# A change to a kernel

A Trainium2 kernel in Tile. Each change is traced through the code before it is run; then its result is given, and at the end why.

## The inputs

From the reference program:

~~~python
kernel_name = 'mk_xattn_ffn_d1_seqx_r2_36c7b2'
~~~

The reference program's inputs, by name, type and shape:

~~~text
x: float32 [32, 100, 512]
ctx_1024: float32 [32, 722, 512]
L0_xattn_WQ: float32 [512, 512]
L0_xattn_WK: float32 [512, 512]
L0_xattn_WV: float32 [512, 512]
L0_xattn_Wfc: float32 [512, 512]
L0_xattn_bfc: float32 [512]
L0_ffn_gate_w: float32 [16, 512]
L0_ffn_Wg: float32 [16, 1024, 512]
L0_ffn_Wu: float32 [16, 1024, 512]
L0_ffn_Wd: float32 [16, 512, 1024]
L0_ffn_Ws_g: float32 [1024, 512]
L0_ffn_Ws_u: float32 [1024, 512]
L0_ffn_Ws_d: float32 [512, 1024]
~~~

## The kernel

This version passes the check below. Parts that the changes do not touch are left out, as marked.

~~~python
from contextlib import ExitStack, nullcontext
import concourse.bass as bass
import concourse.tile as tile
from concourse import mybir
from concourse._compat import with_exitstack
F32 = mybir.dt.float32
FR = mybir.dt.float32r
U32 = mybir.dt.uint32
AF = mybir.ActivationFunctionType
ALU = mybir.AluOpType
AX = mybir.AxisListType
PSUM = bass.MemoryType.PSUM
B, S, D, H, DK = 32, 100, 512, 16, 32
T = B * S
NE, CAP, FF = 16, 12, 1024
NC4 = D // 128
NFC = FF // 128
# ... lines 18 to 24 stand in the diff
KS = 1
FC_AT = 9
BUF = dict(cr=4, raw=6, cx=8, x=5, v=2, kk=2, kt=3, vt=2, q=3, p=5, pt=5, y=2, pj=2, sc=1, tr=2)
GROUPS = [3, 2, 3, 3, 3, 3, 3, 3, 2]
GMAX = 384
NSLOT = B * CAP
NST = NSLOT // 128
# ... lines 32 to 34 left out
def f32(ap):
    return ap.bitcast(F32)
# ... lines 37 to 47 left out
def attention(tc, K, F):
    nc = tc.nc
    with ExitStack() as ctx, ExitStack() as kvctx:
        def pool(name, bufs, stack=ctx, **kw):
            return stack.enter_context(tc.tile_pool(name=name, bufs=bufs, **kw))
# ... lines 53 to 56 left out
        cst = pool("a_c", 1)
# ... lines 58 to 60 left out
        ptp = pool("a_pt", BUF["pt"])
        yp = pool("a_y", BUF["y"])
# ... lines 63 to 70 left out
        xnp = [pool("a_xn0", 1, kvctx, side="right"), xn1]
        scctx = ctx.enter_context(ExitStack())
        ps_kv = pool("a_kv", BUF["pj"], space=PSUM)
        ps_sc = pool("a_sc", BUF["sc"], scctx, space=PSUM, side="right")
        ps_ms = pool("a_ms", BUF["tr"], space=PSUM)
        mask = cst.tile([S, S], F32, name="mask")
        WH, WL = [], []
        for w, wpool in enumerate((wkp, wvp, wqp)):
            WH.append(wpool.tile([128, NC4, D], FR, name=f"wh{w}"))
            WL.append(wpool.tile([128, NC4, D], FR, name=f"wl{w}"))
        nsb = K.nsb
        def split(hi, lo, src, eng=None):
            nc.scalar.copy(hi, src)
            (eng or nc.vector).tensor_tensor(lo, src, f32(hi), ALU.subtract)
# ... lines 85 to 95 left out
        def split_wc(w, c, r, eng=None):
            cs = slice(c * 128, (c + 1) * 128)
            split(WH[w][:, :, cs], WL[w][:, :, cs], r.rearrange("p (d n) -> p d n", d=NC4), eng)
        cur = {}
        def ctx_load(j, d):
# ... lines 101 to 103 left out
            cur["cr", j, d] = cr
        def ctx_split(j, d, eng=nc.gpsimd):
            n = KVB[j] * 128
            cr = cur.pop(("cr", j, d))
            h = cxp.tile([128, KMAX], FR, name="cxh")
            l = cxp.tile([128, KMAX], FR, name="cxl")
            nc.scalar.copy(h[:, 0:n], cr[:, 0:n])
            eng.tensor_tensor(l[:, 0:n], cr[:, 0:n], f32(h[:, 0:n]), ALU.subtract)
# ... lines 112 to 120 stand in the diff
            cur["x", sb, b] = xt
        def x_stats(sb, b):
            st = stp.tile([S, 6], F32, name="bst")
            mv = stp.tile([S, 2], F32, name="mv")
            rs = stp.tile([S, 1], F32, name="rs")
            nc.vector.bn_stats(st, cur["x", sb, b])
            nc.vector.bn_aggr(mv, st)
            nc.gpsimd.tensor_scalar(rs, mv[:, 1:2], EPS, None, ALU.add)
            nc.gpsimd.tensor_tensor(rs, rs, K.nhalf[0:S, 0:1], ALU.pow)
            cur["mv", sb, b] = mv, rs
        def x_norm(sb, b):
# ... lines 132 to 140 stand in the diff
            cs = slice(b * S, (b + 1) * S)
            split(cur["xh", sb][:, :, cs], cur["xl", sb][:, :, cs], tp[:, :, 0:S])
        def vproj(j, i):
            ps = ps_kv.tile([128, D], F32, name="kv")
            cs = slice(i * 128, (i + 1) * 128)
            ch, cl = cur["ch", j], cur["cl", j]
            mm3(nc, ps, [((ch[d][:, cs], cl[d][:, cs]),
                          (WH[1][:, d, :], WL[1][:, d, :])) for d in range(NC4)],
                by_term=(j == 0))
            return ps
        def vkeep(j, i, ps):
            v = vtp.tile([128, D], F32, name="vt")
            nc.scalar.copy(v, ps)
            t0 = (KSTART[j] + i) * 128
            nc.sync.dma_start(K.vD[t0:t0 + 128, :], v)
        def kproj(j, c):
            n = KVB[j] * 128
            cs = slice(c * 128, (c + 1) * 128)
            ch, cl = cur["ch", j], cur["cl", j]
            pk = ps_kv.tile([128, D], F32, name="kv")
            mm3(nc, pk[:, 0:n], [((WH[0][:, d, cs], WL[0][:, d, cs]),
                                  (ch[d][:, 0:n], cl[d][:, 0:n])) for d in range(NC4)],
                by_term=(j == 0))
            return pk
        def kkeep(j, c, pk):
            t0, n = KSTART[j] * 128, KVB[j] * 128
            kk = kkp.tile([128, KMAX], F32, name="kk")
            nc.scalar.copy(kk[:, 0:n], pk[:, 0:n])
            nc.sync.dma_start(K.kD[:, c, t0:t0 + n], kk[:, 0:n])
        def kload(u):
            sb, c = divmod(u, NC4)
            kt = ktp.tile([128, SB], F32, name="kt")
            nc.sync.dma_start(kt, K.kD[:, c, sb * SB:(sb + 1) * SB])
            cur["k", u] = kt
        def vload(sb):
            v = vp.tile([S, 4, D], F32, name="v")
            nc.sync.dma_start(v, K.vD[sb * SB:(sb + 1) * SB, :].rearrange("(b s) d -> s b d", b=4))
            for b in range(4):
                cur["v", sb, b] = v[:, b, :]
        def qproj(u):
            sb, c = divmod(u, NC4)
            cs = slice(c * 128, (c + 1) * 128)
            nh, nl = cur["xh", sb], cur["xl", sb]
            pq = ps_kv.tile([128, D], F32, name="kv")
# ... lines 185 to 191 left out
        def scores(u):
            q, kt = cur["q", u], cur["k", u]
            sc = ps_sc.tile([S, 4, D], F32, name="sc")
            for b in range(4):
                cs = slice(b * S, (b + 1) * S)
                for h in range(4):
                    rows = slice(32 * h, 32 * h + 32)
                    nc.tensor.matmul(sc[:, h, cs], q[rows, cs], kt[rows, cs], start=True, stop=True)
            cur["sc", u] = sc
        def sm_max(u, hb):
# ... lines 202 to 204 left out
            for bb in range(2):
                b = hb * 2 + bb
                cs = slice(b * S, (b + 1) * S)
# ... lines 208 to 220 left out
        def sm_sum(u, hb):
            p, pv, mx = cur["p", u, hb]
            sm = stp.tile([S, 8], F32, name="sm")
# ... lines 224 to 226 left out
        def sm_mul(u, hb):
            pv, sm = cur["p", u, hb][1], cur["sm", u, hb]
            nc.gpsimd.tensor_tensor(pv, pv, sm[:, :, None].to_broadcast([S, 8, S]), ALU.mult)
        def p_turn(u, b):
            p = cur["p", u, b // 2][0]
            tp = ps_ms.tile([128, NC4, 128], F32, name="ms")
# ... lines 233 to 235 left out
        def p_keep(u, b):
            pt = ptp.tile([S, 4, S], F32, name="pt")
            nc.scalar.copy(pt, cur["tp", u, b][0:S, :, 0:S])
            cur["pt", u, b] = pt
        def values(u):
            sb, c = divmod(u, NC4)
            ys = ps_ms.tile([128, NC4, 128], F32, name="ms")
            for b in range(4):
                pt, v = cur["pt", u, b], cur["v", sb, b]
# ... lines 245 to 249 left out
        def y_keep(u):
            sb, c = divmod(u, NC4)
# ... lines 252 to 255 left out
        NU = nsb * NC4
        blocks = range(2, len(KVB))
        def prologue():
# ... lines 259 to 277 left out
            for b in range(2, 4):
                x_load(0, b)
# ... lines 280 to 289 left out
            x_stats(0, 0)
# ... lines 291 to 294 left out
            x_norm(0, 0)
            x_stats(0, 1)
            x_stats(0, 2)
            x_norm(0, 1)
            x_stats(0, 3)
            for d in range(NC4):
                ctx_split(1, d, nc.vector)
            x_norm(0, 2)
            x_norm(0, 3)
# ... lines 304 to 308 left out
            x_load(1, 0)
            vkeep(0, 1, p0)
            for c in range(NC4):
                kkeep(1, c, kproj(1, c))
                if c == 0:
                    for b in range(4):
                        x_turn(0, b)
                if c:
                    split_wc(2, c, wq[c], nc.gpsimd)
# ... lines 318 to 326 stand in the diff
                mine, a, back = u < NU, u - 1, u - 2
                a = a if a >= 0 else None
                back = back if back >= 0 else None
                j, ck = divmod(u - KS, NC4)
                j += 2
                kv = mine and j in blocks
                vv = kv and ck < KVB[j]
                jn, d = divmod(u + NC4 - KS, NC4)
                jn += 2
# ... lines 336 to 348 stand in the diff
                    fr = load_w(3, u - FC_AT)
                if u == FC_AT + NC4:
                    F.load_consts()
                if end == 0:
                    F.chunk_load()
                    F.chunk_load()
                if end == 1:
                    pr.add(0)
                    pr.stats(0)
                    pr.rsqrt(0)
                if end == 2:
                    pr.add(2)
                    pr.stats(2)
                    pr.rsqrt(1)
                    pr.store(0)
# ... lines 364 to 372 left out
                if end == 0:
                    pr.bias(0)
                if end == 1:
                    pr.bias(1)
# ... lines 377 to 381 left out
                    sm_exp(a, 0)
                if end == 0:
                    pr.split_y(0)
                if back is not None:
                    p_turn(back, 0)
# ... lines 387 to 394 stand in the diff
                    pr.norm(1)
                if a is not None:
                    sm_exp(a, 1)
                    sm_sum(a, 0)
                    sm_mul(a, 0)
                if kv:
# ... lines 401 to 405 left out
                if end == 2:
                    pr.turn(0)
                    pr.norm(2)
                if mine and c == 1:
                    vload(sb)
                if back is not None:
                    p_turn(back, 2)
# ... lines 413 to 423 stand in the diff
                    pr.bias(2, nc.vector)
                    pr.add(1)
                    pr.stats(1)
                if mine and jn in blocks:
                    ctx_split(jn, d)
                if FC_AT <= u < FC_AT + NC4:
                    F.fc_split(u - FC_AT, fr)
                if u == 0:
                    vkeep(1, 1, vproj(1, 1))
# ... lines 433 to 439 stand in the diff
                    pr.fc(2)
                if end == 2:
                    F.chunk_split(0, 1)
                    pr.turn(1)
                if back is not None:
                    values(back)
                if end == -1:
                    kvctx.close()
                    F.open_first()
                    pr = F.prep(0, lambda: ps_kv.tile([128, D], F32, name="kv"),
                                lambda: ps_ms.tile([128, NC4, 128], F32, name="ms"))
                    pr.load_y()
                    for i in range(pr.nt):
                        pr.load_x(i)
            last = NU - 1
            pr.store(1)
# ... lines 456 to 463 left out
            pr.turn(2)
            values(last - 1)
            for hb in range(2):
# ... lines 467 to 469 left out
                if hb == 0:
                    y_keep(last - 1)
                    pr.logits()
                    F.chunk_split(0, 2)
            pr.store(2)
# ... lines 475 to 478 left out
            pr.tokens()
# ... lines 480 to 485 left out
class FeedForward:
    def __init__(self, tc, K, top):
        self.tc, self.K, self.nc = tc, K, tc.nc
        self.starts = [sum(GROUPS[:g]) for g in range(len(GROUPS))]
        self.sw, self.raws, self.asked, self.nxt = {}, {}, 0, 0
        self.pend = self.late = None
        self.scat = {}
        def pool(name, bufs):
            return top.enter_context(tc.tile_pool(name=name, bufs=bufs, side="right"))
        wfp = pool("f_wf", 1)
# ... lines 496 to 502 stand in the diff
        self.stacks = [top.enter_context(ExitStack()) for _ in range(3)]
    def load_consts(self):
        nc, K, gw, gr = self.nc, self.K, self.gw, self.gr
        nc.sync.dma_start(self.bfc, K.bfc)
        nc.sync.dma_start(self.base, K.base)
        nc.sync.dma_start(gr, K.gwT)
        nc.gpsimd.memset(f32(gw), 0.0)
        nc.scalar.copy(gw[:, :, 0:NE], gr)
        nc.vector.tensor_tensor(gw[:, :, 32:32 + NE], gr, f32(gw[:, :, 0:NE]), ALU.subtract)
    def fc_split(self, d, r):
        nc = self.nc
        nc.scalar.copy(self.wfh[:, d, :], r)
        nc.vector.tensor_tensor(self.wfl[:, d, :], r, f32(self.wfh[:, d, :]), ALU.subtract)
    def pool(self, k, name, bufs, **kw):
        return self.stacks[k].enter_context(
            self.tc.tile_pool(name=name, bufs=bufs, reuse_waits="tile", **kw))
    def open_first(self):
# ... lines 520 to 526 stand in the diff
        self.xnp = pool("f_xn", FB["xn"])
        self.wp = [pool("f_w0", 1), pool("f_w1", 1)]
        self.xtp = [pool("f_xt0", 1)]
        self.gp = pool("f_g", FB["g"])
        self.hp = pool("f_h", FB["h"])
    def open_gu(self):
        self.ps_gu = self.pool(1, "f_gu", 3, space=PSUM, side="right")
    def open_rest(self):
        def pool(name, bufs, **kw):
            return self.pool(2, name, bufs, **kw)
        self.wp += [pool(f"f_w{f}", 1) for f in range(2, NFC)]
        self.xtp.append(pool("f_xt1", 1))
        self.cst = pool("f_c", 1)
        self.ps_m = pool("f_m", 2, space=PSUM)
        self.ps_dn = pool("f_dn", 3, space=PSUM)
    def xt_tiles(self):
        p = self.xtp[self.nxt % 2]
        self.nxt += 1
        return (p.tile([128, NC4, GMAX], FR, name="xh"), p.tile([128, NC4, GMAX], FR, name="xl"))
    def chunk_load(self):
        n = self.asked
        if n < NFC * (self.K.ne + 2):
            self.raws[n] = self.rawp.tile([128, 3 * D], F32, name="wraw")
            e = n // NFC % (self.K.ne + 1)
            self.nc.sync.dma_start(self.raws[n], self.K.wE[e, n % NFC])
            self.asked += 1
    def chunk_split(self, n, part=None):
        nc, f = self.nc, n % NFC
        if n not in self.sw:
            hl = self.wp[f].tile([128, 2, 3 * D], FR, name=f"whl{f}")
# ... lines 557 to 559 left out
        cs = slice(0, 3 * D) if part is None else slice(part * D, (part + 1) * D)
        nc.scalar.copy(h[:, cs], r[:, cs])
        nc.vector.tensor_tensor(l[:, cs], r[:, cs], f32(h[:, cs]), ALU.subtract)
        if part in (None, 2):
            self.chunk_load()
    def prep(self, g, pm=None, pt=None):
        if pm is None:
            pm = lambda: self.ps_m.tile([128, D], F32, name="m")
            pt = lambda: pm().rearrange("p (c t) -> p c t", c=NC4)
        return Prep(self, g, pm, pt)
# ... lines 570 to 581 left out
    def hidden(self, nt, pg, pu, wh, wl):
# ... lines 583 to 585 left out
        nc.vector.tensor_tensor(g[:, 0:t], g[:, 0:t], pu[:, 0:t], ALU.mult)
        hh = self.hp.tile([128, GMAX], FR, name="hh")
        hl = self.hp.tile([128, GMAX], FR, name="hl")
        nc.scalar.copy(hh[:, 0:t], g[:, 0:t])
        nc.vector.tensor_tensor(hl[:, 0:t], g[:, 0:t], f32(hh[:, 0:t]), ALU.subtract)
        return hh, hl, wh, wl
    def down(self):
        if not self.pend:
            return
        acc, f, nt, sink, (hh, hl, wh, wl) = self.pend
        self.pend = None
        for i in range(nt):
            cs = slice(i * 128, (i + 1) * 128)
            if f == 0:
                acc.append(self.ps_dn.tile([128, D], F32, name="dn"))
            mm3(self.nc, acc[i], [((hh[:, cs], hl[:, cs]), (wh[:, 2 * D:], wl[:, 2 * D:]))],
                first=(f == 0), last=(f == NFC - 1))
            if f == NFC - 1:
                sink(i, acc[i])
    def begin(self, ready):
        self.ready = {0: ready}
        xh, xl, x1s = ready
        self.started = self.gate_up_mm(0, xh, xl, GROUPS[0])
    def begun(self):
        self.started = self.hidden(GROUPS[0], *self.started)
    def job(self, e, xh, xl, nt, sink, mid, post):
        acc = []
        for f in range(NFC):
            if self.started:
                parts, self.started = self.started, None
            else:
                parts = self.gate_up(e * NFC + f, xh, xl, nt)
            for p in mid.get(f, []):
                p()
            self.down()
            self.pend = acc, f, nt, sink, parts
            for p in post.get(f, []):
                p()
    def run(self):
        self.open_rest()
# ... lines 626 to 642 stand in the diff
                        at(post, 1 + i, lambda i=i: q.store(i))
                        at(mid, 2 + i, lambda i=i: q.turn(i))
# ... lines 645 to 678 stand in the diff
                    at(post, f, lambda f=f: self.chunk_split(NFC + f - 1))
            xh, xl, x1s = self.ready.pop(g)
            self.job(0, xh, xl, GROUPS[g], self.shared_sink(self.starts[g], x1s), mid, post)
            if g + 1 < ng:
                self.ready[g + 1] = p.done()
        for e in range(self.K.ne):
            mid, post = {}, {}
# ... lines 686 to 692 stand in the diff
            for f in range(1, NFC):
                at(post, f, lambda f=f: self.chunk_split(NFC * (e + 2) + f - 1))
            xh, xl = self.xg
            self.job(e + 1, xh, xl, NST, self.expert_sink(e), mid, post)
        q, ne = self.late, self.K.ne
        xh, xl = self.xg
        self.job(ne + 1, xh, xl, q.nt, q.sink, {},
                 {0: [lambda: self.chunk_split(NFC * (ne + 2) - 1)], 5: [q.load_out]})
        self.down()
    def shared_sink(self, t0, x1s):
        def sink(i, ps):
            self.nc.vector.tensor_tensor(x1s[i], ps, x1s[i], ALU.add)
            self.nc.sync.dma_start(self.K.out[(t0 + i) * 128:(t0 + i + 1) * 128, :], x1s[i])
# ... lines 706 to 730 stand in the diff
            i = e * NST + j
            o = self.x1p.tile([128, D], F32, name="x1")
            nc.scalar.activation(o, ps, AF.Copy, scale=r.wsl[:, i:i + 1])
            ins = nc.gpsimd.indirect_dma_start(
                out=self.K.out, out_offset=bass.IndirectOffsetOnAxis(ap=r.isl[:, i:i + 1], axis=0),
                in_=o, in_offset=None, compute_op=ALU.add).ins
            for x in scat.get(e, []):
                tc.declare_no_dep(ins, x, reason="one expert's slots are different tokens")
            for x in scat.get(e - 1, []):
                tc.add_manual_dep(ins, x.name, mybir.DependencyInfo(
                    mybir.DependencyClass.Sync, mybir.DependencyReason.DATA))
            scat.setdefault(e, []).append(ins)
        return sink
class Prep:
# ... lines 745 to 751 stand in the diff
        self.yr = F.bigp.tile([128, NC4, GMAX], F32, name="big")
        F.nc.sync.dma_start(self.yr[:, :, 0:n],
                            F.K.yD[:, :, t0 * 128:t0 * 128 + n].rearrange("c p t -> p c t"))
    def split_y(self, i=None):
        nc, yr, n = self.F.nc, self.yr, self.nt * 128
        if not i:
            self.yh = self.F.yp.tile([128, NC4, GMAX], FR, name="yh")
            self.yl = self.F.yp.tile([128, NC4, GMAX], FR, name="yl")
        cs = slice(0, n) if i is None else slice(i * 128, (i + 1) * 128)
        nc.scalar.copy(self.yh[:, :, cs], yr[:, :, cs])
        nc.vector.tensor_tensor(self.yl[:, :, cs], yr[:, :, cs], f32(self.yh[:, :, cs]), ALU.subtract)
    def rows(self, i):
        return slice((self.t0 + i) * 128, (self.t0 + i + 1) * 128)
    def load_x(self, i):
        self.xb[i] = self.F.x1p.tile([128, D], F32, name="x1")
        self.F.nc.sync.dma_start(self.xb[i], self.F.K.x[self.rows(i), :])
    def bias(self, i, eng=None):
        (eng or self.F.nc.gpsimd).tensor_tensor(self.xb[i], self.xb[i], self.F.bfc, ALU.add)
    def fc(self, i):
        F, cs = self.F, slice(i * 128, (i + 1) * 128)
        self.ps[i] = self.pm()
        mm3(F.nc, self.ps[i], [((self.yh[:, d, cs], self.yl[:, d, cs]),
                                (F.wfh[:, d, :], F.wfl[:, d, :])) for d in range(NC4)])
    def add(self, i):
        self.F.nc.vector.tensor_tensor(self.xb[i], self.ps.pop(i), self.xb[i], ALU.add)
    def stats(self, i):
        F, nc = self.F, self.F.nc
        st = F.stp.tile([128, 6], F32, name="bst")
        mv = F.stp.tile([128, 2], F32, name="mv")
        nc.vector.bn_stats(st, self.xb[i])
        nc.vector.bn_aggr(mv, st)
        self.mv[i] = mv
    def rsqrt(self, i):
        F, nc = self.F, self.F.nc
        rs = F.stp.tile([128, 1], F32, name="rs")
        nc.gpsimd.tensor_scalar(rs, self.mv[i][:, 1:2], EPS, None, ALU.add)
        nc.gpsimd.tensor_tensor(rs, rs, F.K.nhalf[:, 0:1], ALU.pow)
        self.mv[i] = self.mv[i], rs
    def norm(self, i):
        F, nc = self.F, self.F.nc
        mv, rs = self.mv[i]
        xn = F.xnp.tile([128, D], F32, name="xn")
        nc.vector.tensor_scalar(xn, self.xb[i], mv[:, 0:1], rs, ALU.subtract, ALU.mult)
        self.xn[i] = xn
    def ln(self, i):
        self.add(i)
        self.stats(i)
        self.rsqrt(i)
        self.norm(i)
# ... lines 801 to 814 stand in the diff
        for t, xx in enumerate((self.xh, self.xl)):
# ... lines 816 to 822 stand in the diff
    def tokens(self):
        F, nc, nt, t0 = self.F, self.F.nc, self.nt, self.t0
        tk = self.pm()
        for i in range(nt):
            nc.tensor.transpose(tk[:, i * NE:(i + 1) * NE], self.lt[:, i * 128:(i + 1) * 128],
                                F.K.ident[0:NE, 0:NE])
        nc.vector.tensor_copy(F.LG[:, t0:t0 + nt, :],
                              tk[:, 0:nt * NE].rearrange("p (i e) -> p i e", e=NE))
    def done(self):
        return self.xh, self.xl, [self.xb[i] for i in range(self.nt)]
class Late(Prep):
# ... lines 834 to 845 stand in the diff
            super().bias(i)
    def store(self, i):
        super().store(i)
        self.F.nc.sync.dma_start(self.F.K.out[self.rows(i), :], self.xb[i])
    def turn(self, i):
        if i == 0:
            self.xh, self.xl = self.F.xt_tiles()
            self.F.nxt -= 1
        super().turn(i)
    def keep(self):
        n = self.nt * 128
        for k, t in enumerate((self.xh, self.xl)):
            self.F.nc.sync.dma_start(self.F.K.xT[k], f32(t[:, :, 0:n]))
    def load(self):
        F, n = self.F, self.nt * 128
        F.xg = F.xt_tiles()
        for k, t in enumerate(F.xg):
            F.nc.sync.dma_start(f32(t[:, :, 0:n]), F.K.xT[k])
    def load_out(self):
        F = self.F
        self.o = []
        for i in range(self.nt):
            o = F.x1p.tile([128, D], F32, name="x1")
            F.nc.sync.dma_start(o, F.K.out[self.rows(i), :])
            self.o.append(o)
    def sink(self, i, ps):
        F = self.F
        F.nc.vector.tensor_tensor(self.o[i], ps, self.o[i], ALU.add)
        F.nc.sync.dma_start(F.K.out[self.rows(i), :], self.o[i])
class Route:
    def __init__(self, F):
# ... lines 877 to 885 stand in the diff
        nc.vector.tensor_reduce(sm[:, 1], LG, AX.X, ALU.add)
        nc.vector.reciprocal(sm[:, 1], sm[:, 1])
        nc.vector.tensor_tensor(LG, LG, sm[:, 1, :, None].to_broadcast([128, NT, NE]), ALU.mult)
    def turn(self, b0, nb, store=False):
        F, nc = self.F, self.nc
        if self.so is None:
            self.so = F.bigp.tile([128, NC4, GMAX], F32, name="big").rearrange("p c t -> p (c t)")
            self.at = b0
        for t0 in range(b0, b0 + nb, 4):
            nt = min(4, b0 + nb - t0)
            o = (t0 - self.at) * 128
            tb = F.ps_m.tile([128, D], F32, name="m")
            for i in range(nt):
                nc.tensor.transpose(tb[0:NE, i * 128:(i + 1) * 128], F.LG[:, t0 + i, :], F.K.ident)
            nc.vector.tensor_copy(self.so[0:NE, o:o + nt * 128], tb[0:NE, 0:nt * 128])
        if store:
            n = b0 + nb - self.at
            nc.sync.dma_start(F.K.sD[:, self.at * 128:(self.at + n) * 128],
                              self.so[0:NE, 0:n * 128])
            self.so = None
    def load(self):
        F, nc = self.F, self.nc
        sc = F.bigp.tile([128, NC4, GMAX], F32, name="big")
# ... lines 909 to 916 stand in the diff
        nc.vector.max_index(i8[:, j, 0:8], v8[:, j, 0:8], sv[:, j, :])
        nc.vector.match_replace(s2[:, j, :], v8[:, j, 0:8], sv[:, j, :], -1.0)
        nc.vector.max(v8[:, j, 8:16], s2[:, j, :])
# ... lines 920 to 934 stand in the diff
        for t in range(2):
            nc.tensor.transpose(ps[:, t * n:(t + 1) * n], self.rr[:, t, :], F.K.ident[0:n, 0:n])
        self.wsl = F.cst.tile([128, n], F32, name="wsl")
# ... lines 938 to 943 stand in the diff
    K = Env()
    K.nsb, K.ne = NSB, NE
    K.x, K.ctxT, K.wA, K.wE, K.bfc, K.gwT, K.mask, K.base, K.out = \
        x, ctxT, wA, wE, bfc, gwT, mask, base, out
    dram = ctx.enter_context(tc.tile_pool(name="dram", bufs=1, space=bass.MemoryType.DRAM))
    K.kD = dram.tile([128, NC4, T], F32, name="kD")
    K.vD = dram.tile([T, D], F32, name="vD")
    K.yD = dram.tile([NC4, 128, T], F32, name="yD")
    K.xn = dram.tile([T, D], F32, name="xnD")
    K.xT = dram.tile([2, 128, NC4, GROUPS[-1] * 128], F32, name="xTD")
    K.sD = dram.tile([NE, T], F32, name="sD")
    K.rD = dram.tile([2, NE * NSLOT], F32, name="rD")
    top = ctx.enter_context(tc.tile_pool(name="top", bufs=1))
    K.ident = top.tile([128, 128], F32, name="ident")
    K.nhalf = top.tile([128, 4], F32, name="nhalf")
# ... lines 959 to 967 stand in the diff
    import concourse.bacc as bacc
    from concourse.bass_utils import run_bass_kernel_spmd
    g = {k: np.asarray(v) for k, v in inputs.items()}
    a, m = "L0_xattn_", "L0_ffn_"
    def kxm(w):
        return w.T.reshape(NC4, 128, -1).transpose(1, 0, 2)
# ... lines 974 to 980 stand in the diff
    wE = [chunks(g[m + "Ws_g"], g[m + "Ws_u"], g[m + "Ws_d"])]
    for e in range(NE):
        wE.append(chunks(g[m + "Wg"][e], g[m + "Wu"][e], g[m + "Wd"][e]))
    ctx = g["ctx_1024"][:, :S]
    rows = np.arange(128)[:, None] * 4 + np.arange(4)[None, :]
    arrays = {
        "x": g["x"].reshape(T, D),
        "ctxT": ctx.reshape(T, NC4, 128).transpose(1, 2, 0),
# ... lines 989 to 998 stand in the diff
    args = [nc.dram_tensor(k, list(v.shape), F32, kind="ExternalInput").ap() for k, v in arrays.items()]
    args.append(nc.dram_tensor("out_0_dram", [T, D], F32, kind="ExternalOutput").ap())
    with tile.TileContext(nc, **TCKW) as tc:
        tile_kernel(tc, *args)
    r = run_bass_kernel_spmd(nc, [arrays], core_ids=[0])
    return r.results[0]["out_0_dram"].reshape(B, S, D)
~~~

## The check

Each version is built for the chip and then run in the instruction-level simulator with its race detector on. The run must end, and the outputs must be finite and agree with the reference within bounds. A version can fail by a data race, a semaphore race, a deadlock, NaN or inf, wrong values, a read of memory that it has not written, or a refusal by the build. The simulator fills memory that was never written with NaN and refuses most reads of bytes that still belong to an earlier tile. Tile gives a tile its slot at its first write; tiles of one tag take their slots in the order in which the code first writes them, while other ready work may be reordered; a deadlock over slots is found when the kernel is built.

## Change 1, to the kernel above

~~~diff
--- before.py
+++ after.py
@@ -18,7 +18,7 @@
 NSB = 8
 SB = T // NSB
 TCKW = dict(schedule_with_timeline_sim=True)
-FB = dict(x1=6, xn=2, g=2, h=2)
+FB = dict(x1=6, xn=3, g=2, h=2)
 KVB = [2, 2, 3, 3, 3, 3, 3, 3, 3]
 KSTART = [sum(KVB[:j]) for j in range(len(KVB))]
 KMAX = 384
@@ -112,9 +112,6 @@
             cur.setdefault(("ch", j), []).append(h)
             cur.setdefault(("cl", j), []).append(l)
         def x_load(sb, b):
-            if b == 0:
-                cur["xh", sb] = xnp[sb % 2].tile([128, NC4, SB], FR, name="xnh")
-                cur["xl", sb] = xnp[sb % 2].tile([128, NC4, SB], FR, name="xnl")
             xt = xp.tile([S, D], F32, name="xt")
             r0 = (sb * 4 + b) * S
             nc.sync.dma_start(xt, K.x[r0:r0 + S, :])
@@ -132,9 +129,15 @@
             xt = cur["x", sb, b]
             mv, rs = cur["mv", sb, b]
             nc.vector.tensor_scalar(xt, xt, mv[:, 0:1], rs, ALU.subtract, ALU.mult)
-        def x_turn(sb, b):
+        def x_turn(sb, b, own=True):
+            if b == 0:
+                cur["xh", sb] = xnp[sb % 2].tile([128, NC4, SB], FR, name="xnh")
+                cur["xl", sb] = xnp[sb % 2].tile([128, NC4, SB], FR, name="xnl")
             xt = cur["x", sb, b]
-            tp = ps_ms.tile([128, NC4, 128], F32, name="ms")
+            if own:
+                tp = ps_ms.tile([128, NC4, 128], F32, name="ms")
+            else:
+                tp = ps_kv.tile([128, D], F32, name="kv").rearrange("p (c t) -> p c t", c=NC4)
             for dk in range(NC4):
                 nc.tensor.transpose(tp[:, dk, 0:S], xt[:, dk * 128:(dk + 1) * 128],
                                     K.ident[0:S, 0:S])
@@ -318,9 +321,12 @@
                     ctx_split(2, c - 1)
                 else:
                     kload(0)
+            x_load(1, 1)
             ctx_load(3, 0)
+            x_stats(1, 0)
             vkeep(1, 0, vproj(1, 0))
-        with tc.manual_schedule():
+            x_norm(1, 0)
+        with tc.manual_schedule(engines={mybir.EngineType.Pool}):
             prologue()
             for u in range(NU):
                 sb, c = divmod(u, NC4)
@@ -336,13 +342,14 @@
                 jl, dl = divmod(u + NC4 + 2 - KS, NC4)
                 jl += 2
                 xs = mine and sb + 1 < nsb
+                xn = divmod(u + 5, NC4) if u + 5 < NU else None
                 end = u - (NU - 3)
                 if mine:
                     if u > 0:
                         kload(u)
                     if jl in blocks and (jl, dl) != (3, 0):
                         ctx_load(jl, dl)
-                    sn, bn = divmod(u + 5, NC4)
+                    sn, bn = divmod(u + 6, NC4)
                     if sn < nsb:
                         x_load(sn, bn)
                 if FC_AT <= u < FC_AT + NC4:
@@ -387,8 +394,8 @@
                     p_turn(back, 1)
                     p_keep(back, 0)
                     p_keep(back, 1)
-                if xs:
-                    x_stats(sb + 1, c)
+                if xn:
+                    x_stats(*xn)
                 if end == 0:
                     pr.split_y(1)
                 if end == 2:
@@ -413,11 +420,11 @@
                     p_turn(back, 3)
                     p_keep(back, 2)
                     p_keep(back, 3)
-                if xs:
-                    x_norm(sb + 1, c)
                 if a is not None:
                     sm_sum(a, 1)
                     sm_mul(a, 1)
+                if xn:
+                    x_norm(*xn)
                 if end == 0:
                     pr.split_y(2)
                 if end == 1:
@@ -433,7 +440,7 @@
                 if vv:
                     vkeep(j, ck, vproj(j, ck))
                 if xs:
-                    x_turn(sb + 1, c)
+                    x_turn(sb + 1, c, vv)
                 if end == 0:
                     pr.fc(0)
                 if end == 1:
@@ -496,7 +503,7 @@
         self.wfh = wfp.tile([128, NC4, D], FR, name="wfh")
         self.wfl = wfp.tile([128, NC4, D], FR, name="wfl")
         self.bfc = wfp.tile([128, D], F32, name="bfc")
-        self.base = wfp.tile([128, 4], F32, name="base")
+        self.base = wfp.tile([128, 5], F32, name="base")
         self.gr = wfp.tile([128, NC4, NE], F32, name="gr")
         self.gw = wfp.tile([128, NC4, 64], FR, name="gw")
         self.LG = wfp.tile([128, T // 128, NE], F32, name="LG")
@@ -520,7 +527,8 @@
         def pool(name, bufs):
             return self.pool(0, name, bufs, side="right")
         self.stp = pool("f_st", 4)
-        self.bigp = pool("f_big", 2)
+        self.bigp = pool("f_big", 1)
+        self.gxp = pool("f_gx", 3)
         self.yp = pool("f_y", 1)
         self.rawp = pool("f_raw", 2)
         self.x1p = pool("f_x1", FB["x1"])
@@ -626,17 +634,25 @@
         ng = len(GROUPS) - 1
         def at(d, f, *calls):
             d.setdefault(f, []).extend(calls)
+        preps, r = {}, Route(self)
+        self.route = r
+        q = self.late = Late(self, ng)
+        def ask(g):
+            preps[g] = self.prep(g)
+            preps[g].load_y()
         for g in range(ng):
             mid, post = {}, {}
+            p = preps.get(g + 1)
             if g == 0:
                 for f in range(NFC - 2):
                     at(post, f, lambda f=f: self.chunk_split(f + 2))
-            if g + 1 < ng:
-                p = self.prep(g + 1)
-                z = 0
-                if g + 2 == ng:
-                    z = 1
-                    q = self.late
+                p = preps[1] = self.prep(1)
+                at(post, 0, p.load_y)
+            if g < ng - 1:
+                own = g == ng - 3
+                z = 1 if g == 0 else 2 if own else 0
+                at(post, 0, *[lambda p=p, i=i: p.load_x(i) for i in range(p.nt)])
+                if own:
                     for i in range(q.nt):
                         at(mid, i, lambda i=i: q.fc(i))
                         at(post, i, lambda i=i: q.ln(i))
@@ -645,34 +661,48 @@
                     at(post, 3, q.keep)
                     at(mid, 4, q.logits)
                     at(post, 4, q.tokens)
-                at(post, z, p.load_y, *[lambda i=i: p.load_x(i) for i in range(p.nt)])
-                at(post, z + 1, *[lambda i=i: p.bias(i) for i in range(p.nt)])
-                at(post, z + 1, p.split_y)
+                    at(post, 1, lambda p=p: p.load_y())
+                at(post, z, p.split_y)
+                at(post, 1, *[lambda p=p, i=i: p.bias(i) for i in range(p.nt)])
                 for i in range(p.nt):
-                    f = z + 2 + i
+                    f = z + 1 + i
                     at(mid, f, lambda p=p, i=i: p.fc(i))
-                    at(post, f, lambda p=p, i=i: p.ln(i))
-                    at(post, min(f + 1, 7), lambda p=p, i=i: p.store(i))
-                    at(mid, min(f + 2, 7), lambda p=p, i=i: p.turn(i))
-                if z == 0:
+                    if own:
+                        at(post, f, lambda p=p, i=i: p.ln(i))
+                        at(post, min(f + 1, 7), lambda p=p, i=i: p.store(i))
+                        at(mid, min(f + 2, 7), lambda p=p, i=i: p.turn(i))
+                    else:
+                        f = (2, 3, 3)[i]
+                        at(post, f, lambda p=p, i=i: p.ln(i))
+                        at(post, f + 1, lambda p=p, i=i: p.store(i))
+                        at(post, f + 2, lambda p=p, i=i: p.quarters(i))
+                        at(post, 6 if g == ng - 2 else f + 3, lambda p=p, i=i: p.turn(i))
+                if not own:
                     at(mid, 7, p.logits)
                     at(post, 7, p.tokens)
-            if g + 3 == ng:
-                q = self.late = Late(self, ng)
-                at(post, 5, q.load_y)
-                at(post, 6, q.bias)
-                at(post, 7, q.split_y)
+                if g == ng - 4:
+                    at(post, 6, q.load_y)
+                    at(post, 6, q.load_rows)
+                    at(post, 7, q.bias, q.split_y)
+                    preps[ng - 2] = self.prep(ng - 2)
+                elif g + 2 < ng:
+                    at(post, 7, lambda g=g: ask(g + 2))
+            if g == ng - 2:
+                o = preps[g]
+                at(mid, 0, o.logits)
+                at(post, 0, o.tokens)
+                n = self.starts[ng - 1]
+                at(post, 1, lambda n=n: Route.softmax(self, 0, n))
+                at(post, 3, lambda: r.turn(0, 4), lambda: r.turn(4, 4))
+                at(mid, 4, lambda: r.turn(8, 4, True))
+                at(mid, 5, lambda: r.turn(12, 4), lambda n=n: r.turn(16, n - 16, True))
             if g == ng - 1:
-                r = self.route = Route(self)
-                at(mid, 0, p.logits)
-                at(post, 0, p.tokens, lambda: Route.softmax(self))
-                at(mid, 1, lambda: r.turn(0, 8))
-                at(post, 1, lambda: r.turn(8, 4, True), lambda: r.turn(12, 4))
-                at(mid, 2, lambda: r.turn(16, 8, True))
-                at(post, 2, lambda: r.turn(24, 1, True), r.load)
-                at(post, 3, *[lambda j=j: r.top(j) for j in range(4)], r.exchange)
-                at(mid, 5, r.slots)
-                at(post, 5, lambda: self.gather(0, r))
+                at(post, 0, lambda n=n: Route.softmax(self, n, T // 128))
+                at(mid, 1, lambda n=n: r.turn(n, T // 128 - n, True))
+                at(post, 1, r.load)
+                at(post, 2, *[lambda j=j: r.top(j) for j in range(4)], r.exchange)
+                at(mid, 4, r.slots)
+                at(post, 4, lambda: self.gather(0, r))
                 for i in range(NST):
                     at(mid, 7, lambda i=i: self.gturn(0, i))
                 for f in range(1, NFC):
@@ -686,7 +716,7 @@
             if e + 1 < self.K.ne:
                 at(post, 0, lambda: self.gather(e + 1, r))
                 for i in range(NST):
-                    at(mid, 3 + i, lambda i=i: self.gturn(e + 1, i))
+                    at(post, 4 + i, lambda i=i: self.gturn(e + 1, i))
             else:
                 at(post, 0, self.late.load)
             at(post, 0, lambda: self.chunk_split(NFC * (e + 2) - 1))
@@ -706,25 +736,46 @@
         return sink
     def gather(self, e, r):
         nc = self.nc
-        self.gx = self.bigp.tile([128, NST, D], F32, name="big")
+        self.gx = []
         for j in range(NST):
-            i = e * NST + j
-            nc.gpsimd.indirect_dma_start(
-                out=self.gx[:, j, :], out_offset=None, in_=self.K.xn,
-                in_offset=bass.IndirectOffsetOnAxis(ap=r.isl[:, i:i + 1], axis=0))
+            g = self.gxp.tile([128, NC4, 128], F32, name="gx")
+            self.gx.append(g)
+            if e == 0:
+                nc.gpsimd.indirect_dma_start(
+                    out=g.rearrange("p c f -> p (c f)"), out_offset=None, in_=self.K.xn,
+                    in_offset=bass.IndirectOffsetOnAxis(ap=r.isl[:, j:j + 1], axis=0))
+                continue
+            for k in range(4):
+                i = (e * NST + j) * 4 + k
+                nc.gpsimd.indirect_dma_start(
+                    out=g[:, k, :], out_offset=None,
+                    in_=self.K.xn.rearrange("t (a f) -> (t a) f", f=128),
+                    in_offset=bass.IndirectOffsetOnAxis(ap=r.iq[:, i:i + 1], axis=0))
     def gturn(self, e, j):
-        nc = self.nc
         if j == 0:
             self.xg = self.xt_tiles()
-        xh, xl = self.xg
-        tp = self.ps_m.tile([128, D], F32, name="m")
-        for d in range(NC4):
-            nc.tensor.transpose(tp[:, d * 128:(d + 1) * 128],
-                                self.gx[:, j, d * 128:(d + 1) * 128], self.K.ident)
-        tv = tp.rearrange("p (c t) -> p c t", c=NC4)
-        cs = slice(j * 128, (j + 1) * 128)
+        if e == 0:
+            self.turn_pe(self.xg, j, self.gx[j].rearrange("p c f -> p (c f)"),
+                         self.ps_m.tile([128, D], F32, name="m").rearrange("p (c t) -> p c t", c=NC4))
+        else:
+            self.turn_dve(self.xg, j, self.gx[j])
+    def turn_pe(self, x, i, rows, tv):
+        nc, cs = self.nc, slice(i * 128, (i + 1) * 128)
+        xh, xl = x
+        rv = rows.rearrange("t (p b) -> t b p", b=NC4)
+        for b in range(NC4):
+            nc.tensor.transpose(tv[:, b, :], rv[:, b], self.K.ident)
         nc.scalar.copy(xh[:, :, cs], tv)
         nc.vector.tensor_tensor(xl[:, :, cs], tv, f32(xh[:, :, cs]), ALU.subtract)
+    def turn_dve(self, x, i, g):
+        nc, cs = self.nc, slice(i * 128, (i + 1) * 128)
+        xh, xl = x
+        if i == 0:
+            self.tx = self.bigp.tile([128, NC4, GMAX], F32, name="big")
+        w = self.tx[:, :, cs]
+        nc.vector.transpose(w, g.rearrange("p j (f b) -> p b j f", b=NC4))
+        nc.scalar.copy(xh[:, :, cs], w)
+        nc.vector.tensor_tensor(xl[:, :, cs], w, f32(xh[:, :, cs]), ALU.subtract)
     def expert_sink(self, e):
         nc, tc, scat, r = self.nc, self.tc, self.scat, self.route
         def sink(j, ps):
@@ -745,7 +796,7 @@
     def __init__(self, F, g, pm, pt):
         self.F, self.pm, self.pt = F, pm, pt
         self.t0, self.nt = F.starts[g], GROUPS[g]
-        self.xb, self.ps, self.mv, self.xn = {}, {}, {}, {}
+        self.xb, self.ps, self.mv, self.xn, self.gx = {}, {}, {}, {}, {}
         self.xh = None
     def load_y(self):
         F, n, t0 = self.F, self.nt * 128, self.t0
@@ -801,14 +852,19 @@
     def store(self, i):
         self.F.nc.sync.dma_start(self.F.K.xn[self.rows(i), :], self.xn[i])
     def turn(self, i):
-        F, nc, cs = self.F, self.F.nc, slice(i * 128, (i + 1) * 128)
         if self.xh is None:
-            self.xh, self.xl = F.xt_tiles()
-        tv = self.pt()
-        for d in range(NC4):
-            nc.tensor.transpose(tv[:, d, :], self.xn[i][:, d * 128:(d + 1) * 128], F.K.ident)
-        nc.scalar.copy(self.xh[:, :, cs], tv)
-        nc.vector.tensor_tensor(self.xl[:, :, cs], tv, f32(self.xh[:, :, cs]), ALU.subtract)
+            self.xh, self.xl = self.F.xt_tiles()
+        x = self.xh, self.xl
+        if i in self.gx:
+            self.F.turn_dve(x, i, self.gx.pop(i))
+        else:
+            self.F.turn_pe(x, i, self.xn[i], self.pt())
+    def quarters(self, i):
+        g = self.gx[i] = self.F.gxp.tile([128, NC4, 128], F32, name="gx")
+        for a in range(NC4):
+            self.F.nc.sync.dma_start(
+                g[a * 32:(a + 1) * 32],
+                self.F.K.xn[self.rows(i), a * 128:(a + 1) * 128].rearrange("(j i) f -> i j f", i=32))
     def logits(self):
         F, nc, n = self.F, self.F.nc, self.nt * 128
         lg = self.pm()
@@ -816,7 +872,7 @@
             for d in range(NC4):
                 nc.tensor.matmul(lg[0:64, 0:n], F.gw[:, d, :], xx[:, d, 0:n],
                                  start=(t == 0 and d == 0), stop=(t == 1 and d == NC4 - 1))
-        lt = F.yp.tile([NE, D], F32, name="so")
+        lt = F.yp.tile([NE, GMAX], F32, name="so")
         nc.scalar.copy(lt[:, 0:n], lg[32:32 + NE, 0:n])
         nc.vector.tensor_tensor(lt[:, 0:n], lt[:, 0:n], lg[0:NE, 0:n], ALU.add)
         self.lt = lt
@@ -834,12 +890,10 @@
     def __init__(self, F, g):
         m = lambda: F.ps_m.tile([128, D], F32, name="m")
         super().__init__(F, g, m, lambda: m().rearrange("p (c t) -> p c t", c=NC4))
-    def load_y(self):
+    def load_rows(self):
         F = self.F
-        super().load_y()
-        x = F.bigp.tile([128, NC4, GMAX], F32, name="big").rearrange("p c t -> p (c t)")
         for i in range(self.nt):
-            self.xb[i] = x[:, i * D:(i + 1) * D]
+            self.xb[i] = F.gxp.tile([128, NC4, 128], F32, name="gx").rearrange("p c f -> p (c f)")
             F.nc.sync.dma_start(self.xb[i], F.K.x[self.rows(i), :])
     def bias(self):
         for i in range(self.nt):
@@ -877,9 +931,9 @@
         self.F, self.nc = F, F.nc
         self.so = None
     @staticmethod
-    def softmax(F):
-        nc, LG, NT = F.nc, F.LG, T // 128
-        sm = F.cst.tile([128, 2, NT], F32, name="rsm")
+    def softmax(F, a, b):
+        nc, LG, NT = F.nc, F.LG[:, a:b, :], b - a
+        sm = F.gxp.tile([128, NC4, 128], F32, name="gx")[:, 0:2, 0:NT]
         nc.vector.tensor_reduce(sm[:, 0], LG, AX.X, ALU.max)
         nc.vector.tensor_tensor(LG, LG, sm[:, 0, :, None].to_broadcast([128, NT, NE]), ALU.subtract)
         nc.scalar.activation(LG, LG, AF.Exp)
@@ -909,8 +963,10 @@
         self.sv, self.s2 = sc[:, :, 0:S], sc[:, :, S:2 * S]
         nc.sync.dma_start(self.sv, F.K.sD.rearrange("e (b t) -> (e b) t", t=S)
                           .rearrange("(p j) t -> p j t", j=4))
-        self.v8 = F.cst.tile([128, 4, 16], F32, name="v8")
-        self.i8 = F.cst.tile([128, 4, 16], U32, name="i8")
+        g = F.gxp.tile([128, NC4, 128], F32, name="gx")
+        self.v8 = g[:, 0, 0:64].rearrange("p (j c) -> p j c", j=4)
+        self.i8 = g[:, 1, 0:64].bitcast(U32).rearrange("p (j c) -> p j c", j=4)
+        self.pk = g[:, 2, 0:8 * CAP].rearrange("p (t j c) -> p t j c", t=2, j=4)
     def top(self, j):
         nc, v8, i8, sv, s2 = self.nc, self.v8, self.i8, self.sv, self.s2
         nc.vector.max(v8[:, j, 0:8], sv[:, j, :])
@@ -920,15 +976,20 @@
         nc.vector.max_index(i8[:, j, 8:16], v8[:, j, 8:16], s2[:, j, :])
     def exchange(self):
         F, nc = self.F, self.nc
-        pk = F.cst.tile([128, 2, 4, CAP], F32, name="pk")
+        pk = self.pk
         nc.vector.tensor_copy(pk[:, 0], self.v8[:, :, 0:CAP])
         nc.vector.tensor_copy(pk[:, 1], self.i8[:, :, 0:CAP])
         nc.vector.tensor_tensor(pk[:, 1], pk[:, 1],
-                                F.base[:, :, None].to_broadcast([128, 4, CAP]), ALU.add)
+                                F.base[:, 0:4, None].to_broadcast([128, 4, CAP]), ALU.add)
         nc.sync.dma_start(F.K.rD.rearrange("t (p s) -> p t s", p=128),
                           pk.rearrange("p t j c -> p t (j c)"))
-        self.rr = F.cst.tile([NE * NST, 2, 128], F32, name="rr")
+        self.rr = F.gxp.tile([128, NC4, 128], F32, name="gx")[0:NE * NST, 0:2, :]
         nc.sync.dma_start(self.rr, F.K.rD.rearrange("t (i l) -> i t l", l=128))
+        self.rq = F.gxp.tile([128, NC4, 128], F32, name="gx")[0:NE * NST * 2, 0:2, :]
+        self.rq = self.rq.rearrange("m h (a i) -> m h a i", a=4)
+        for a in range(4):
+            nc.sync.dma_start(self.rq[:, :, a, :],
+                              F.K.rD[1].rearrange("(h m i) -> m h i", h=2, i=32))
     def slots(self):
         F, nc, n = self.F, self.nc, NE * NST
         ps = F.ps_m.tile([128, D], F32, name="m")
@@ -938,6 +999,12 @@
         self.isl = F.cst.tile([128, n], U32, name="isl")
         nc.vector.tensor_copy(self.wsl, ps[:, 0:n])
         nc.vector.tensor_copy(self.isl, ps[:, n:2 * n])
+        ps = F.ps_m.tile([128, D], F32, name="m")
+        for h in range(2):
+            nc.tensor.transpose(ps[:, h * 2 * n:(h + 1) * 2 * n],
+                                self.rq[:, h].rearrange("m a i -> m (a i)"), F.K.ident[0:2 * n, 0:2 * n])
+        self.iq = F.cst.tile([128, 4 * n], U32, name="iq")
+        nc.vector.tensor_scalar(self.iq, ps[:, 0:4 * n], 4.0, F.base[:, 4:5], ALU.mult, ALU.add)
 @with_exitstack
 def tile_kernel(ctx, tc, x, ctxT, wA, wE, bfc, gwT, ident, mask, base, out):
     nc = tc.nc
@@ -959,9 +1026,9 @@
     nc.scalar.dma_start(K.ident, ident)
     nc.vector.memset(K.nhalf, -0.5)
     F = FeedForward(tc, K, ctx)
-    attention(tc, K, F)
     E = mybir.EngineType
     with tc.manual_schedule(engines={E.PE, E.Activation, E.DVE, E.SP}):
+        attention(tc, K, F)
         F.run()
 def kernel(**inputs):
     import numpy as np
@@ -974,7 +1041,7 @@
     def chunks(wg, wu, wd):
         parts = []
         for w in (wg, wu):
-            t = w.reshape(NFC, 128, NC4, 128).transpose(0, 3, 2, 1)
+            t = w.reshape(NFC, 128, 128, NC4).transpose(0, 2, 3, 1)
             parts.append(t.reshape(NFC, 128, D))
         parts.append(wd.T.reshape(NFC, 128, D))
         return np.concatenate(parts, axis=2)
@@ -989,10 +1056,10 @@
         "wA": np.stack([kxm(g[a + n]) for n in ("WK", "WV", "WQ", "Wfc")]),
         "wE": np.stack(wE),
         "bfc": np.broadcast_to(g[a + "bfc"], (128, D)),
-        "gwT": kxm(g[m + "gate_w"]),
+        "gwT": g[m + "gate_w"].T.reshape(128, NC4, NE),
         "ident": np.eye(128, dtype=np.float32),
         "mask": np.where(np.tril(np.ones((S, S), bool)), 0.0, -1e30).astype(np.float32),
-        "base": ((rows % B) * S).astype(np.float32),
+        "base": np.hstack([(rows % B) * S, np.arange(128)[:, None] // 32]).astype(np.float32),
     }
     arrays = {k: np.ascontiguousarray(v) for k, v in arrays.items()}
     nc = bacc.Bacc("TRN2", target_bir_lowering=False, num_devices=1)
~~~

### Trace

1. Hunks in order.
 - `FB` xn goes 2→3.
 - `x_load` loses the xnh/xnl tiles. `x_turn` gains them, plus `own`, which picks tag "ms" or "kv".
 - The prologue adds x_load(1,1), x_stats(1,0) and x_norm(1,0). The loop loads index u+6 and normalises u+5.
 - `base` becomes [128,5].
 - "f_big" goes 2→1 and a new pool "f_gx" has 3 slots.
 - `run` is rescheduled, and softmax and Route.turn are split in two.
 - Gathers for e≥1 read quarter rows through `iq`. Turns use `turn_pe` or `turn_dve`. `quarters` is new.
 - `so` becomes [NE, GMAX]. Late rows and the routing scratch move to gx.
 - `rq`/`iq` are new.
 - `manual_schedule` is nested.
 - Host layouts of wE, gwT and base change.

2. Attention x tiles, 5 slots. The prologue loads indices 0..3, then 4, and 5 comes after x_turn(0,0..3) in program order, so slot 0 is free. At u=0, index 6 is loaded, 5 normalised, 4 turned. At u=26, xn=(7,3), loaded at u=25. At u=27, `u + 5 < NU` fails (32) and x_turn(7,3) uses the norm from u=26. Three tiles are live, and every key is set before use.

3. Does moving xnh break a reader? x_turn(sb+1,0) runs at c=0 of block sb, and qproj of block sb+1 comes later. For block 0, x_turn(0,0) precedes the others. Some callers are left out, but the printed turns come a block early.

4. Tag "kv" in x_turn: the [128,512] tile is viewed as [128,4,128], one bank. It is taken only when `vv` is false, and split reads it at once. The pr.fc uses of kv start at end==0 (u=29), where sb=7 and xs is false. No held kv tile blocks it.

5. Feature layout. `turn_pe` puts feature 4p+b at partition p, block b. wE is `w.reshape(NFC, 128, 128, NC4).transpose(0, 2, 3, 1)`, which is [f, p, b, col], the same split. gwT is reshape(128, NC4, NE), also the same. Wfc multiplies y and stays.

6. `turn_dve`. quarters give g[32a+i, j, f'] = xn[32j+i, 128a+f']. With f'=4f+b, each 32×32 block (b,j) transposes to out[32a+f, b, 32j+i]. The feature is 4(32a+f)+b, which matches step 5. Input [128,4,4,32] and output [128,4,128] both hold 512 elements per partition. The Trainium skill says the VectorE transpose works in 32×32 blocks in SBUF. It does not say how the builder compares the two shapes.

7. iq. rD[1] has 16·384=6144 entries; h=2, i=32 gives m=96=NE·NST·2. Transposing rq[:,h] (96×128) fills columns 96h..96h+95. Column c, partition 32a+i holds slot 32c+i, and `gather` uses column (3e+j)·4+k. The value is 4·token + p//32, a row of "(t a) f" with a as quarter. 192 columns fit one bank, and 12799 is exact in fp32. The layout equals that of step 6.

8. Could ln run before fc? For g=0, z=1 and fc sits at mid 2+i while ln sits at post (2,3,3)[i]. A third tile would have fc at mid 4 and ln at post 3, a KeyError on `self.ps.pop(i)`. But GROUPS[1]=2, so i stops at 1. For z=0, fc is at 1,2,3 and ln at 2,3,3; f_m holds fc1 and fc2 after ln0, two slots. Own has ln at its own f.

9. Tag "big", one slot.
 - g=0: load_y post 0, split post 1, tx at posts 5–6, then ask(2) post 7 and split at g=1 post 0.
 - g=4: turns at posts 5,6,6. In the post 6 list they stand before q.load_y; q.split_y is post 7.
 - g=5: p.load_y post 1, split post 2, ask(7) post 7.
 - g=6: split post 0, `so` from post 3 to its store at mid 4, a second `so` in mid 5 (tiles 12..19), tx post 6.
 - g=7: so mid 1, sc post 1.
 - Experts: only tx.
 No lifetimes interleave. The first `so` needs 12·128=1536 columns, exactly 4·384.

10. Tag "gx", three slots. At g=4, quarters0 is freed by turn0 (post 5), quarters1 and 2 by post 6, then load_rows takes two. Those last until the out stores at g=5 posts 1–2. g=6: sm post 1, then quarters 4,5,5; the third reuses the slot of sm. g=7: sm, g (v8/i8/pk), rr, then rq in the slot of sm. The slots transposes at mid 4 free rr and rq, and g ends with the pk DMA. gather(0) at post 4 follows, its gturn at mid 7; gather(1) at e=0 post 0. No cycle.

11. Preps lookups: ask(2) in job 0, ask(3), ask(4), ask(5) in jobs 1–3, preps[6] in job 4, ask(7) in job 5. Each `preps.get(g + 1)` finds its entry. `r` exists from the start.

12. Softmax ranges. n=starts[7]=20. Group 6 tokens (17..19) come at g=6 post 0, before softmax post 1. Group 7 tokens (20..22) come at g=6 post 7 and group 8 tokens (23,24) at g=5. The second softmax covers 20..24 at g=7 post 0, and turn(20,5) follows. No tile is normalised twice.

13. x1, six slots: load_x at post 0 follows `down` of the previous group's f=7, where the sinks run. Three current plus three new fit. xn, three slots: own lifetimes are posts 3→mid 5, 4→6, 5→7, which fits. Late's xh shares parity with p; keep post 3 and logits mid 4 precede p.turn at mid 5.

14. Legality. DMA sides of quarters are [32,4,128], with dim 0 as partitions. iq's tensor_scalar has a PSUM tensor and an fp32 [128,1] pointer. pk takes 96 columns, rr 48 rows, rq 96 rows, rr and rq written by their DMAs before reading. The store→quarters order goes through tracked DRAM K.xn.

15. Space: big −6144, gx +6144, xn +2048, so −512. In cst: v8 −256, i8 −256, pk −384, rr −1024, rsm about −224, iq +768. That nets about +160 bytes; the total cannot be formed from the printed lines.

16. Schedule nesting: attention was wholly manual. Now the outer set {PE, Activation, DVE, SP} and inner {Pool} together cover it if they combine. The builder's rule for nesting is not visible. If Pool or the rest were freer, dependencies would still hold.

17. Weighing: no fault followed from a printed line. The riskiest new access is the quarter gather read by `turn_dve`, closed by `ps[:, 0:4 * n], 4.0, F.base[:, 4:5]` with p//32 as quarter. What remains is a tight space margin, the shape rule of the transpose and the nesting. The forecast is that it passes.

Verdict before the run: it passes the check (chance of passing: 77 in 100).

### Result

The version passed the check.

## Why change 1 passed

A near version deadlocked:

~~~text
DeadlockException: Deadlock detected!
Tile m_9026 (needed by I-9027, InstMatmult from kernel.py::953) is waiting for a slot of tag 'm' (without tag= or offset=, a tile's tag is its name) of pool 'f_m' (bufs=2); all of that tag's slots are held by m_8947, m_9012.
If the tiles on a line above must be live at the same time, raise bufs= for their tag or give some of them another tag.
  line 1068, in kernel: with tile.TileContext(nc, **TCKW) as tc:
~~~

From that version to this one:

~~~diff
--- before.py
+++ after.py
@@ -694,5 +694,5 @@
                 n = self.starts[ng - 1]
                 at(post, 1, lambda n=n: Route.softmax(self, 0, n))
-                at(mid, 3, lambda: r.turn(0, 4), lambda: r.turn(4, 4))
+                at(post, 3, lambda: r.turn(0, 4), lambda: r.turn(4, 4))
                 at(mid, 4, lambda: r.turn(8, 4, True))
                 at(mid, 5, lambda: r.turn(12, 4), lambda n=n: r.turn(16, n - 16, True))
~~~

The tightest place is tag "m" of pool "f_m", which has two slots, during job g=6. With z=0, `p.fc(i)` takes an "m" tile at mid 1, 2 and 3, while `p.ln(i)`, whose `add` reads and releases it, runs at post `(2, 3, 3)[i]`. After the `fc` call of mid 3, the tiles of fc(1) and fc(2) are both held until post 3.

`at(post, 3, lambda: r.turn(0, 4), lambda: r.turn(4, 4))` keeps this right. It is appended after the two `p.ln` calls of post 3, so both slots are free when `Route.turn` takes its own tile. Each turn copies its tile out at once.

The near version put the same calls in mid 3, appended behind `p.fc(2)`. Their transposes then need a third "m" tile, and the releases stand later in the written order of the manually scheduled engines. The message names pool 'f_m', bufs=2, two held tiles and a waiting InstMatmult. The holders are likely fc(1) and fc(2), and the waiter the first transpose of `r.turn(0, 4)`. The rule comes from the code's order and the message: a third live tile cannot get a slot. The build stopped, so no program reached a chip.

The trace in hindsight. The forecast was right. Step 8 came nearest: it counted "f_m holds fc1 and fc2 after ln0, two slots", but never placed `r.turn` of g=6 against that pair. Steps 9 and 12 followed `r.turn` only through "big" and `F.LG`. One sentence of step 11 is false, without effect on the forecast: `preps.get(g + 1)` returns None in job 0, where `p = preps[1] = self.prep(1)` then supplies the entry, and in job 7, where `p` is not used. The pass settles, for this kernel, the doubts of steps 6, 15 and 16: the transpose's shapes, the space margin and the nested `manual_schedule` were accepted. Step 3 rested partly on left-out callers, and step 16 left the nesting rule open.

To carry over. When a callback moves between the mid and post lists of a manually ordered job, count the live tiles of every tag it allocates at that exact place, including those whose reader comes only later in the same step.
